# A change to a kernel

A Trainium2 kernel in raw Bass. Each change is traced through the code before it is run; then its result is given, and at the end why.

## The inputs

From the reference program:

~~~python
kernel_name = 'mk_conv_preact_d2_conv_nchw512_361ed1'
~~~

The reference program's inputs, by name, type and shape:

~~~text
x: float32 [8, 512, 32, 32]
L0_conv_Wqkv: float32 [512, 1536]
L0_conv_bqkv: float32 [1536]
L0_conv_Wout: float32 [512, 512]
L0_conv_bout: float32 [512]
L1_conv_ln_w: float32 [512]
L1_conv_ln_b: float32 [512]
L1_conv_wq: float32 [8, 64, 64]
L1_conv_wk: float32 [8, 64, 64]
L1_conv_wv: float32 [8, 64, 64]
L1_conv_w_out: float32 [512, 512]
L1_conv_b_out: float32 [512]
L1_conv_off_dw_w: float32 [64, 1, 6, 6]
L1_conv_off_dw_b: float32 [64]
L1_conv_off_pw_w: float32 [2, 64]
L1_conv_cpb_w1: float32 [128, 2]
L1_conv_cpb_b1: float32 [128]
L1_conv_cpb_w2: float32 [128, 128]
L1_conv_cpb_b2: float32 [128]
L1_conv_cpb_w3: float32 [1, 128]
L1_conv_cpb_b3: float32 [1]
~~~

## The kernel

This version passes the check below. Parts that the changes do not touch are left out, as marked.

~~~python
from contextlib import ExitStack
import concourse.bass as bass
from concourse import mybir
ALU = mybir.AluOpType
ACT = mybir.ActivationFunctionType
F32 = mybir.dt.float32
F32R = mybir.dt.float32r
BF16 = mybir.dt.bfloat16
AX = mybir.AxisListType
P = 128
B, C, HW = 8, 512, 1024
CT = C // P
HEADS, D = 8, 64
PAIRS = HEADS // 2
KT = HW // P
# ... lines 16 to 19 left out
PXT = HW // P
# ... lines 21 to 23 left out
SEG = WIN * PTS * C // 4
STEPS = PAIRS * KT
OUTS = STEPS // 2
PIECES = 4
MAXES = 12
FIRST_ROWS = 2 * C
SBUF_END = 228096
# ... lines 31 to 33 left out
def ring_uses():
    names = [("v", n, 0) for n in range(4)] + [("q", 0, 0), ("k", 0, 0), ("s", 0, 0), ("s", 1, 0)]
    def attend(j):
        return [("at", 0, j), ("at", 3, j)]
    def output(j):
        return [("av", 0, j), ("av", 3, j), ("o1", 0, j), ("o1", 1, j)]
    for i in range(B):
# ... lines 41 to 43 left out
        names += [("o0", n, i) for n in range(CT)]
# ... lines 45 to 54 left out
        elif i:
# ... lines 56 to 62 left out
def build(nc, x, wqkv, bqk, bv, wo0, bo0, lnw, lnb, lnwt, lnbt, wqT, wkT, wvT, woT, bo1, dww, dwb, pwT,
          w1T, b1, w2T, b2, w3c, b3, c_ident, c_gavg, c_gxy, c_grid, out):
    with ExitStack() as ctx:
        def sb(name, shape, dt=F32):
            return ctx.enter_context(nc.sbuf_tensor(name, shape, dt))
        def sem(name):
            return ctx.enter_context(nc.semaphore(name))
        def at(name, shape, offset, dt=F32):
            return nc.alloc_sbuf_tensor_at(name, shape, dt, offset=offset)
# ... lines 72 to 75 left out
        VB = sb("b_v", [P, C])
        BO0 = sb("b_out0", [P, CT])
        BO1 = sb("b_out1", [P, CT])
        LNW = sb("ln_w", [P, C])
        LNB = sb("ln_b", [P, C])
# ... lines 81 to 96 left out
        AT_QK = SBUF_END - 32768
        AT_XH = AT_QK - 16384
# ... lines 99 to 101 left out
        AT_PB = AT_V - 16384
        AT_PT = AT_PB - 32768
        AT_OT = AT_PT - 16384
        AT_A = AT_OT - 16384
        AT_XP = AT_A - 16384
        QK = at("qk_halves", [P, 2, 4, HW], AT_QK, F32R)
        X = at("x_image", [P, CT, HW], AT_QK)
        XH = at("x_hi", [P, CT, HW], AT_XH, F32R)
        XL = at("x_lo", [P, CT, HW], AT_XL, F32R)
        WQ = at("wqk_ring", [P, 2, 2, CT, P], AT_WQ, F32R)
        V = at("values", [P, KT, C], AT_V)
        PB = at("exps", [P, 4, HW], AT_PB)
        PT = at("exps_turned", [P, 2, 2, KT, 2 * P], AT_PT)
        OT = at("attended", [P, CT, HW], AT_OT)
# ... lines 116 to 121 stand in the diff
        WB1 = at("mlp_w1b1", [3, P], AT_PB)
        WB1R = at("mlp_w1_rest", [3, P], AT_PB + 512)
        WB1P = at("mlp_w1_parts", [3, 3, P], AT_PB + 1024, BF16)
        W2 = at("mlp_w2", [P, P], AT_PB + 2048)
        ONES = at("ones", [P, SEG * 4 // P], AT_PB + 4096, BF16)
        X2 = PB
# ... lines 128 to 141 stand in the diff
        BSR = PB[:, 0, 0:512]
        BS = PB[:, 0, 512:768].rearrange("p (b t e) -> p b t e", b=PXT, t=CT)
        PAUSE = sb("pause_dve", [P, 1])
        PW = sb("pixel_weights", [P, C])
        HAT = sb("hats", [64, 16, 8])
        BNS = sb("bn_stats", [P, CT, 2, 6])
        GST = sb("channel_stats", [P, CT, 2])
        GSS = sb("group_stats", [P, CT, 2])
        SQ = sb("mean_squares", [P, CT])
# ... lines 151 to 168 left out
        KV = sb("sampled", [P, CT, 64])
# ... lines 170 to 177 left out
        PS = ctx.enter_context(nc.psum_tensor("banks", [P, 8, 512], F32))
        BIG = PS[:, 0:4].rearrange("p (r s) n -> p r (s n)", r=2)
        TB = PS[:, 4:6]
        TB_ALL = TB.rearrange("p s n -> p (s n)")
        OB = PS[:, 6]
        MB = PS[:, 7]
        GSO = OB[:, 256:264]
        GSM = MB[:, 0:8]
        OM_ALL = PS[:, 6:8].rearrange("p s n -> p (s n)")
        rows_dram = nc.dram_tensor("mlp_rows", [ROWS, PTS, WIN * C], BF16).ap()
# ... lines 188 to 193 stand in the diff
        w_in = sem("w_in")
        w1_out = sem("w1_out")
        w1_in = sem("w1_in")
        w1_split = sem("w1_split")
        w_ready = sem("w_ready")
        full = [sem("ring_full0"), sem("ring_full1")]
        free = [sem("ring_free0"), sem("ring_free1")]
        x_in = sem("x_in")
# ... lines 202 to 207 stand in the diff
        gn_sum = sem("gn_sum")
        gn_var = sem("gn_var")
        gn_rstd = sem("gn_rstd")
        tpx_full = [sem("pixel_rows_tb_full"), sem("pixel_rows_om_full")]
        tpx_done = [sem("pixel_rows_tb_done"), sem("pixel_rows_om_done")]
        avm_full = sem("av_om_full")
        avm_done = sem("av_om_done")
        atb_full = sem("at_tb_full")
        atb_done = sem("at_tb_done")
        atm_full = sem("at_om_full")
        atm_done = sem("at_om_done")
        avb_full = sem("av_tb_full")
        avb_done = sem("av_tb_done")
        xn = sem("xn")
        xh_done = sem("xh_done")
        xl_done = sem("xl_done")
# ... lines 224 to 240 left out
        ot_done = sem("ot_done")
# ... lines 242 to 244 left out
        wo0_in = sem("wo0_in")
        wo1_in = sem("wo1_in")
        xr_in = [sem("xr_in0"), sem("xr_in1"), sem("xr_in2"), sem("xr_in3")]
        x2_out = sem("x2_out")
# ... lines 249 to 292 left out
        o1c_full = sem("o1c_full")
        o1c_done = sem("o1c_done")
        o1d_full = sem("o1d_full")
        o1d_done = sem("o1d_done")
        y_out = sem("y_out")
        dve_step = sem("dve_step")
        pool_step = sem("pool_step")
        def slot(name):
            return BIG[:, USE[name] % 2]
        def wait_full(eng, name):
            eng.wait_ge(full[USE[name] % 2], USE[name] // 2 + 1)
# ... lines 304 to 310 left out
        def freed(ins, name):
            ins.then_inc(free[USE[name] % 2], 1)
# ... lines 313 to 315 left out
        def az_window(w):
            at = AZ[w * 64:(w + 1) * 64, w * 4:w * 4 + 1]
            return bass.AP(at.tensor, at.offset, [[at.ap[0][0], 64], [C + 8, PXT], [64, 8], [1, 4]])
# ... lines 319 to 333 left out
        def _(sp):
# ... lines 335 to 345 left out
            sp.dma_start(W[:, :, 2 * C:3 * C],
                         wqkv.rearrange("(t p) n -> p t n", p=P)[:, :, 2 * C:3 * C]).then_inc(wv_raw, 16)
            sp.dma_start(W[:, :, 0:2 * C],
                         wqkv.rearrange("(t p) n -> p t n", p=P)[:, :, 0:2 * C]).then_inc(wqk_raw, 16)
            for dst, src in loads:
                sp.dma_start(dst, src).then_inc(w_in, 16)
            sp.wait_ge(zeroed, 1)
            padded = [(W3Z[:, 31:32], w3c)]
            for h in range(2):
                rows = slice(64 * h, 64 * h + 64)
                padded.append((PWZ[rows, 2 * h:2 * h + 2], pwT))
                for dst, src in ((WQB, wqT), (WKB, wkT), (WVB, wvT)):
                    padded.append((dst[rows, :, rows], src.rearrange("(t h) i o -> h i t o", h=2)[h]))
            for dst, src in padded:
                sp.dma_start(dst, src).then_inc(w_in, 16)
# ... lines 361 to 366 left out
            for w, src in enumerate((WQS, WKS)):
                sp.dma_start(wqk_dram[:, w].rearrange("c p h t m -> p c (h t m)"),
                             src[:].rearrange("p c h t m -> p c (h t m)").bitcast(F32)).then_inc(split_out, 16)
# ... lines 370 to 379 left out
            def load_wq(c, i):
                g = 2 * PAIRS * i + c
                if c < 2 and i:
                    sp.wait_ge(piece_full, (i - 1) * MAXES + (10 if c == 0 else 12))
                elif c in (2, 3) and i:
                    wait_full(sp, ("q" if c == 2 else "k", 0, i))
                elif c >= 4:
                    sp.wait_ge(piece_full, i * MAXES + (c - 4) * 2 + 2)
# ... lines 388 to 393 stand in the diff
                sp.dma_start(rc_dram[b].rearrange("m q -> q m"), RC[:, b], allow_slow_non_contiguous=True)\
                    .then_inc(rc_out[b], 16)
                sp.wait_ge(rc_out[b], i * 128 + 16 * k + 16)
                wait_after(sp, ot_done, i * OUTS + u - 1)
                for h in range(2):
                    sp.dma_start(RB[D * h:D * h + D, b],
                                 rc_dram[b, 2 * h:2 * h + 2].rearrange("m q -> (m q)").partition_broadcast(D))\
                        .then_inc(rb_in[b], 16)
            def rows_to_dram(j):
# ... lines 403 to 405 left out
                for s in range(PTS):
                    sp.dma_start(rows_dram[0:6, s].rearrange("b (o n) -> o b n", n=C), E[s:64:PTS]).then_inc(rows_out, 16)
            def load_rows(part, j):
                sp.wait_ge(rows_out, (j + 1) * 16 * PTS)
                cols = (slice(0, FIRST_ROWS), slice(FIRST_ROWS, WIN * C))[part]
                for s in range(4):
                    for d in range(3):
                        sp.dma_start(RR[32 * s + ROWS * d:32 * s + ROWS * d + ROWS, cols], rows_dram[:, s, cols])\
                            .then_inc(rows_in[part], 16)
            def load_residual(j):
                sp.wait_ge(x2_out, 64 * (j + 1))
                for t in range(CT):
# ... lines 418 to 424 stand in the diff
                    if t < 2:
                        wait_emptied(sp, ("o1", t, j))
                    else:
                        sp.wait_ge(o1c_done if t == 2 else o1d_done, j + 1)
                    sp.dma_start(yj[:, t], XR[:, t]).then_inc(y_out, 16)
            for i in range(B):
                for u in range(OUTS):
# ... lines 432 to 437 stand in the diff
                        if u in (9, 11):
                            load_wq(u // 2 - 4, i + 1)
                        if u == 10:
                            wait_full(sp, ("s", 47, i))
                            sp.dma_start(X[:], x[i + 1].rearrange("(t p) n -> p t n", p=P)).then_inc(x_in, 16)
                        if u == 12 and i:
# ... lines 444 to 450 stand in the diff
                for t in range(CT):
                    if t == CT - 1 and i:
                        wait_full(sp, ("o0", t, i))
                        load_rows(0, i - 1)
                    wait_emptied(sp, ("o0", t, i))
                    sp.dma_start(x2_dram[i, :, t], X2[:, t]).then_inc(x2_out, 16)
                if i:
                    load_rows(1, i - 1)
# ... lines 459 to 474 left out
        def _(pool):
# ... lines 476 to 480 left out
            def rstd(dst, src, n, ready, done, k):
                pool.wait_ge(ready, k)
                pool.tensor_tensor(dst, src, NEGHALF[:, 0:n], ALU.pow).then_inc(done, 1)
            link(pool.memset(NEGHALF[:], -0.5))
            rstd(GRS[:], GVE[:], CT, gn_var, gn_rstd, 1)
            for i in range(B):
# ... lines 487 to 490 left out
                if i:
                    wait_full(pool, ("o0", CT - 1, i))
# ... lines 493 to 495 left out
                wait_full(pool, ("tc", CT - 1, i))
                for r in range(PXT):
                    ins = pool.tensor_tensor(XP[:, r], XP[:, r], LNW[:], ALU.mult)
                link(ins)
                for r in range(PXT):
                    ins = pool.tensor_tensor(XP[:, r], XP[:, r], LNB[:], ALU.add)
                ins.then_inc(xp_affine, 1)
            pool.wait_ge(o1d_full, B - 1)
# ... lines 504 to 510 stand in the diff
                for n in range(2):
# ... lines 512 to 519 stand in the diff
            def project_halves(dst, weights, c, ks):
                for k in ks:
                    for a, half in ((0, XH), (0, XL), (1, XH)):
                        mm = pe.matmul(dst, weights[:, a, k], half[:, k, c:c + 512], start=(k == 0 and a == 0 and half is XH),
                                       stop=(k == CT - 1 and a == 1))
                return mm
            def first_pair(w, i):
                name = ("k" if w else "q", 0, i)
                if i:
# ... lines 529 to 533 left out
                for c in (0, 512):
                    mm = project_halves(slot(name)[:, c:c + 512], WQ[:, w] if i else (WQS, WKS)[w][:, 0], c, range(CT))
                filled(mm, name)
            def scores(n, i):
# ... lines 538 to 543 left out
                elif j == 0:
                    pe.wait_ge(piece_free, (i * 3 + p) * PIECES)
                for c in range(2):
                    for a, b in ((0, 2), (0, 3), (1, 2)):
                        for h in range(2):
                            rows = slice(D * h, D * h + D)
                            mm = pe.matmul(slot(("s", 2 * n + h, i))[:, 512 * c:512 * c + 512],
# ... lines 551 to 555 left out
            def turn(n, h, i):
# ... lines 557 to 563 left out
                for kt in range(KT):
                    mm = pe.transpose(TB[:, kt // 4, kt % 4 * P:kt % 4 * P + P],
                                      PB[:, 2 * h + n % 2, kt * P:(kt + 1) * P], IDENT[:])
                mm.then_inc(t_full, 1)
            def value_product(u, half, i):
                p = u // 4
                if half == 0:
                    pe.wait_ge(t_free[0], i * STEPS + 2 * u + 2)
                    pe.wait_ge(t_free[1], i * STEPS + 2 * u + 2)
                    wait_after(pe, ot_done, i * OUTS + u)
                    if u == 0 and i:
                        pe.wait_ge(off_done, i)
                for kt in range(4 * half, 4 * half + 4):
# ... lines 577 to 580 left out
                if half == 1:
# ... lines 582 to 590 left out
            def group_sums(k, dst, after=0):
                pe.wait_ge(gn_in, k)
                wait_after(pe, vz_done, after)
                pe.matmul(dst, GAVG[:], GST[:].rearrange("p t s -> p (t s)"), start=True, stop=True,
                          skip_group_check=True).then_inc(gn_sum, 1)
            def values(n, i):
                if n == 0:
                    pe.wait_ge(xl_done, i * CT + CT)
# ... lines 599 to 601 left out
                for s in range(2):
                    tt = 2 * n + s
                    for k in range(CT):
                        for half, a in ((XH, 0), (XH, 1), (XL, 0)):
                            mm = pe.matmul(slot(("v", n, i))[:, 512 * s:512 * s + 512], half[:, k, P * tt:P * tt + P],
                                           WV[:, a, k], start=(k == 0 and half is XH and a == 0),
                                           stop=(k == CT - 1 and half is XL))
# ... lines 609 to 666 left out
            def pixels(n, i):
# ... lines 668 to 675 left out
                dst = (TB_ALL, OM_ALL)[n % 2] if i else slot(("tp", n, i))
                for s in range(2):
                    for t in range(CT):
                        mm = pe.transpose(dst[:, 512 * s + P * t:512 * s + P * (t + 1)],
# ... lines 680 to 684 left out
            def channel(t, i):
                pe.wait_ge(xp_done, i + 1)
                wait_free(pe, ("tc", t, i))
                for r in range(PXT):
                    mm = pe.transpose(slot(("tc", t, i))[:, P * r:P * (r + 1)], XP[:, r, P * t:P * (t + 1)], IDENT[:])
                filled(mm, ("tc", t, i))
            def queries(i):
                for t in range(CT):
                    wait_free(pe, ("lq", t, i))
                    wait_emptied(pe, ("tc", t, i))
                    for n in range(2):
                        mm = pe.matmul(slot(("lq", t, i))[:, 512 * n:512 * n + 512], WQB[:, t],
                                       A[:, t, 512 * n:512 * n + 512], start=True, stop=True)
                    filled(mm, ("lq", t, i))
            def mlp(j, i):
                def mlp1_unit(u):
                    for w in range(2):
                        rows = slice(32 * (2 * (u % 2) + w), 32 * (2 * (u % 2) + w) + 3 * ROWS)
                        mm = pe.matmul(slot(("h1", u, j))[:, 512 * w:512 * w + 512], W1R[rows],
                                       RR[rows, C * (u // 2):C * (u // 2) + C], start=True, stop=True)
                    filled(mm, ("h1", u, j))
                def mlp1(v):
                    if v * C == FIRST_ROWS:
# ... lines 708 to 732 left out
                for u in range(2):
                    wait_free(pe, ("h1", u, j))
                    mlp1_unit(u)
                    if i is not None:
                        pixels(u, i)
                if i is not None:
# ... lines 739 to 744 left out
                if i is not None:
# ... lines 746 to 756 left out
                if i is not None:
# ... lines 758 to 766 left out
            def attend(j):
                pe.wait_ge(az_done, j * 2 + 2)
                for t in range(CT):
                    if t in (0, 3):
                        wait_free(pe, ("at", t, j))
                    dst = slot(("at", t, j)) if t in (0, 3) else (TB_ALL if t == 1 else OM_ALL)
                    for r in range(PXT):
                        c0 = (r * CT + t) * P
                        mm = pe.transpose(dst[:, P * r:P * r + P], AZ[:, c0:c0 + P], IDENT[:])
                    if t in (0, 3):
                        filled(mm, ("at", t, j))
                    else:
                        mm.then_inc(atb_full if t == 1 else atm_full, 1)
            def apply_values(j):
                for t in range(CT):
                    if t in (0, 3):
                        wait_emptied(pe, ("at", t, j))
                    else:
                        pe.wait_ge(atb_done if t == 1 else atm_done, j + 1)
                    if t in (0, 3):
                        wait_free(pe, ("av", t, j))
                    dst = slot(("av", t, j)) if t in (0, 3) else (TB_ALL if t == 1 else OM_ALL)
                    for n in range(2):
                        mm = pe.matmul(dst[:, 512 * n:512 * n + 512], VZ[:, t],
                                       AT[:, t, 512 * n:512 * n + 512], start=True, stop=True)
                    if t in (0, 3):
                        filled(mm, ("av", t, j))
                    else:
                        mm.then_inc(avb_full if t == 1 else avm_full, 1)
                pe.wait_ge(wo1_in, 16 * (j + 1))
            def applied(n, k, j):
                if n == 0 and k in (1, 2):
                    pe.wait_ge(avb_done if k == 1 else avm_done, j + 1)
# ... lines 800 to 817 stand in the diff
            pe.wait_ge(v_split, 2)
            for n in range(4):
                values(n, 0)
            first_pair(0, 0)
            first_pair(1, 0)
            pe.wait_ge(w_in, 16 * N_LOADS)
            pe.wait_ge(w_ready, 1)
            pe.wait_ge(w1_in, 64)
            scores(0, 0)
            for i in range(B):
                for n in range(STEPS):
# ... lines 829 to 833 left out
                    if n >= 2 and n % 2 == 0:
                        for half in range(2):
                            value_product(n // 2 - 1, half, i)
# ... lines 837 to 861 left out
                    if i and n == 27:
                        similarities(0, i - 1)
                    if i and n == 28:
                        similarities(1, i - 1)
                    if i and n == 30:
                        sampled_values(i - 1)
                for half in range(2):
                    value_product(OUTS - 1, half, i)
                if i + 1 < B:
# ... lines 871 to 877 stand in the diff
                if i + 1 < B:
                    values(3, i + 1)
                if i:
                    mlp(i - 1, i)
                else:
                    for n in range(4):
                        pixels(n, i)
                    first_pair(0, 1)
                    first_pair(1, 1)
# ... lines 887 to 923 left out
        def _(act):
            def high(name, part, first, i, done):
                wait_full(act, (name, 0, i))
                act.activation(QK[:, 0, part], slot((name, 0, i)), ACT.Identity,
# ... lines 928 to 934 left out
            def exp(n, h, i):
                m = 2 * n + h
                act.wait_ge(mx, i * TILES + m + 1)
                if n == 0 and i:
                    act.wait_ge(x2_out, 64 * i)
                if n >= 2:
                    act.wait_ge(t_full, i * TILES + m - 3)
                freed(act.activation(PB[:, 2 * h + n % 2], slot(("s", m, i)), ACT.Exp, bias=NM[:, m:m + 1],
                                     accum_out=SS[:, m:m + 1]), ("s", m, i))
            def copy_turned(n, i):
                act.wait_ge(t_full, i * TILES + 2 * n + 1)
                if n % 2 == 0 and n >= 4:
                    act.wait_ge(av_full, i * OUTS + n // 2 - 1)
# ... lines 948 to 950 left out
                act.activation(PT[:, n // 2 % 2, 0, :, P * j:P * j + P],
                               TB.rearrange("p s (k q) -> p (s k) q", k=4), ACT.Copy).then_inc(t_free[0], 1)
# ... lines 953 to 959 left out
            def keep_sampled(f, j):
                act.wait_ge(kvt_full, 2 * j + f + 1)
                act.activation(PW[:], MB, ACT.Copy).then_inc(kvt_done, 1)
            def keep_similarities(f, j):
                act.wait_ge(simt_full, 2 * j + f + 1)
                act.activation(PW[:], MB, ACT.Copy).then_inc(simt_done, 1)
# ... lines 966 to 975 left out
            def mlp(j, i):
                def relu1(u):
# ... lines 978 to 980 left out
                    act.activation(h1_hi_half(u), slot(("h1", u, j)), ACT.Relu).then_inc(h1_hi, 1)
                for n in range(2):
                    relu1(n)
                    if i is not None:
                        act.wait_ge(tpx_full[0], 2 * (i - 1) + n + 1)
                        act.activation(XP[:, 4 * n:4 * n + 2].rearrange("p b c -> p (b c)"), TB_ALL,
                                       ACT.Copy).then_inc(tpx_done[0], 1)
                act.wait_ge(x2_out, 64 * min(j + 2, B))
                for u in range(UNITS):
# ... lines 990 to 997 left out
                    if i is not None and 14 <= u < 22:
# ... lines 999 to 1006 left out
            def query(t, i):
                wait_full(act, ("lq", t, i))
                freed(act.activation(A[:, t], slot(("lq", t, i)), ACT.Copy), ("lq", t, i))
            def attend(j):
                wait_full(act, ("at", 0, j))
                for a in range(4):
                    ins = act.activation(raster(AT[:, 0])[:, a], windowed(slot(("at", 0, j)))[:, a], ACT.Copy)
                freed(ins, ("at", 0, j))
                act.wait_ge(atm_full, j + 1)
                for a in range(4):
# ... lines 1017 to 1026 stand in the diff
            act.wait_ge(wv_raw, 16)
            for t in range(2):
                act.activation(WV[:, 0, 2 * t:2 * t + 2], W[:, 2 * t:2 * t + 2, 2 * C:3 * C], ACT.Copy)\
                    .then_inc(v_split_hi, 1)
            for t in range(CT):
                x_high(t, 0)
            act.wait_ge(q_scaled, 1)
            for t in range(CT):
                for w, dst in enumerate((WQS, WKS)):
                    act.activation(dst[:, :, 0, t], W[:, t, C * w:C * w + C].rearrange("p (c m) -> p c m", m=P),
                                   ACT.Copy).then_inc(qk_split_hi, 1)
# ... lines 1038 to 1041 left out
            for i in range(B):
                for h in range(2):
                    exp(0, h, i)
                for n in range(STEPS):
# ... lines 1046 to 1054 left out
                        x_high(2 * (n - 28), i + 1)
                        x_high(2 * (n - 28) + 1, i + 1)
                    if n == 0:
                        high_piece(0, i)
                    if piece_of(n + 1):
                        high_piece(n + 1, i)
                    if i and n == 0:
                        gelu(i - 1)
                    if i and n == 1:
# ... lines 1064 to 1070 stand in the diff
                                             scale=GRS[:, t:t + 1], bias=GNB[:, t:t + 1])
                    ins.then_inc(gnorm_act, 1)
                for n in ((0, 2) if not i else ()):
                    wait_full(act, ("tp", n, i))
                    freed(act.activation(XP[:, 2 * n:2 * n + 2].rearrange("p b c -> p (b c)"), slot(("tp", n, i)),
                                         ACT.Copy), ("tp", n, i))
                if i:
                    mlp(i - 1, i)
                    bias_rows(i - 1)
# ... lines 1080 to 1084 left out
                for t in (1, 3):
                    wait_full(act, ("tc", t, i))
                    freed(act.activation(A[:, t], slot(("tc", t, i)), ACT.Identity, scale=LNWT[:, t:t + 1],
# ... lines 1088 to 1114 left out
        def _(dve):
# ... lines 1116 to 1127 left out
            def split_values():
                for t in range(2):
                    dve.wait_ge(v_split_hi, t + 1)
                    dve.tensor_tensor(WV[:, 1, 2 * t:2 * t + 2], W[:, 2 * t:2 * t + 2, 2 * C:3 * C],
                                      WV[:, 0, 2 * t:2 * t + 2].bitcast(F32), ALU.subtract).then_inc(v_split, 1)
            def split_keys():
                for t in range(CT):
                    for w, dst in enumerate((WQS, WKS)):
                        dve.wait_ge(qk_split_hi, 2 * t + w + 1)
                        dve.tensor_tensor(dst[:, :, 1, t], W[:, t, C * w:C * w + C].rearrange("p (c m) -> p c m", m=P),
                                          dst[:, :, 0, t].bitcast(F32), ALU.subtract).then_inc(qk_split, 1)
            def group_parts(src, t):
                for s in range(2):
                    ins = dve.bn_stats(BNS[:, t, s], src[:, t, 512 * s:512 * s + 512])
# ... lines 1142 to 1150 left out
            def group_variance(k, src):
                dve.wait_ge(gn_sum, k)
                link(dve.tensor_copy(GSS[:].rearrange("p t s -> p (t s)"), src))
                link(dve.tensor_tensor(SQ[:], GSS[:, :, 0], GSS[:, :, 0], ALU.mult))
                link(dve.tensor_tensor(GVE[:], GSS[:, :, 1], SQ[:], ALU.subtract))
                dve.tensor_scalar(GVE[:], GVE[:], 0.0, GN_EPS, ALU.max, ALU.add).then_inc(gn_var, 1)
            def normalise(t):
                dve.tensor_scalar(X[:, t], X[:, t], GSS[:, t, 0:1], GRS[:, t:t + 1], ALU.subtract, ALU.mult)\
                    .then_inc(xn, 1)
            def x_low(t, i):
                dve.wait_ge(xh_done, i * CT + t + 1)
                dve.tensor_tensor(XL[:, t], X[:, t], XH[:, t].bitcast(F32), ALU.subtract).then_inc(xl_done, 1)
            def add_value_bias(n, i):
                wait_full(dve, ("v", n, i))
                if n == 0 and i:
                    dve.wait_ge(av_full, i * OUTS)
                freed(dve.tensor_tensor(V[:, 2 * n:2 * n + 2], slot(("v", n, i)).rearrange("p (s c) -> p s c", s=2),
                                        VB[:].unsqueeze(1).broadcast_to([P, 2, C]), ALU.add), ("v", n, i))
            def low(name, part, first_b, i, hi):
                dve.wait_ge(hi, i + 1)
                wait_full(dve, (name, 0, i))
                freed(dve.scalar_tensor_tensor(out=QK[:, 0, part + 1], in0=slot((name, 0, i)),
                                               scalar=BQK[:, first_b:first_b + 1],
                                               in1=QK[:, 0, part].bitcast(F32),
                                               op0=ALU.add, op1=ALU.subtract), (name, 0, i))
            def low_piece(n, i):
# ... lines 1177 to 1179 left out
                dve.scalar_tensor_tensor(out=QK[:, p % 2, part + 1, c:c + 512], in0=MB,
                                         scalar=BQK[:, first_b + p:first_b + p + 1],
                                         in1=QK[:, p % 2, part, c:c + 512].bitcast(F32),
                                         op0=ALU.add, op1=ALU.subtract).then_inc(piece_free, 1)
            def row_max(m, i):
                wait_full(dve, ("s", m, i))
                dve.tensor_reduce(NM[:, m:m + 1], slot(("s", m, i)), AX.X, ALU.max, negate=True).then_inc(mx, 1)
            def copy_turned(n, i):
                dve.wait_ge(t_full, i * TILES + 2 * n + 2)
                if n % 2 == 0 and n >= 4:
                    dve.wait_ge(av_full, i * OUTS + n // 2 - 1)
# ... lines 1191 to 1201 left out
            def outputs(u, i):
                dve.wait_ge(rb_in[u % 2], i * 256 + 32 * (u // 2) + 32)
                dve.wait_ge(av_full, i * OUTS + u + 1)
                if u == 8 and i:
                    dve.wait_ge(rows_out, 16 * PTS * i)
                dve.tensor_tensor(OT[:, u // 4, 256 * (u % 4):256 * (u % 4) + 256], OB[:, 0:256], RB[:, u % 2],
                                  ALU.mult).then_inc(ot_done, 1)
            def residual(t, i):
                wait_full(dve, ("o0", t, i))
                dve.wait_ge(xr_in[t], x_loads(i))
                ins = dve.scalar_tensor_tensor(out=X2[:, t], in0=slot(("o0", t, i)), scalar=BO0[:, t:t + 1],
                                               in1=XR[:, t], op0=ALU.add, op1=ALU.add)
                freed(ins, ("o0", t, i))
                wait_emptied(dve, ("o0", t, i))
            def window(a, i):
                for t in (0, 2):
                    ins = dve.tensor_scalar(windowed(A[:, t])[:, a], raster(X2[:, t])[:, a], GSS[:, t, 0:1],
                                            GRS[:, t:t + 1], ALU.subtract, ALU.mult)
                ins.then_inc(gnorm_dve, 1)
            def pixel_rows(n, i):
                dve.wait_ge(tpx_full[1], 2 * (i - 1) + n // 2 + 1)
                dve.tensor_copy(XP[:, 2 * n:2 * n + 2].rearrange("p b c -> p (b c)"), OM_ALL).then_inc(tpx_done[1], 1)
            def row_stats(r, i):
                if r % 2 == 0 and i:
                    dve.wait_ge(tpx_done[r // 2 % 2], 2 * (i - 1) + r // 4 + 1)
                elif r % 2 == 0:
# ... lines 1228 to 1237 left out
                dve.wait_ge(ln_rstd, i + 1)
                dve.scalar_tensor_tensor(out=LSH[:], in0=LMV[:, :, 0], scalar=-1.0, in1=LRS[:], op0=ALU.mult,
                                         op1=ALU.mult).then_inc(ln_ready, 1)
            def affine(t, i):
                wait_full(dve, ("tc", t, i))
                freed(dve.tensor_scalar(A[:, t], slot(("tc", t, i)), LNWT[:, t:t + 1], LNBT[:, t:t + 1], ALU.mult, ALU.add),
                      ("tc", t, i))
            def convolve(n, i):
                oy, ox = n // 2, n % 2
                q = A[:].rearrange("p t (u y x) -> p (t u) y x", y=8, x=8)[:, :, 3 * oy:3 * oy + 5, 3 * ox:3 * ox + 5]
                w = CW[:].rearrange("p (y x) -> p y x", y=6)[:, 1 - oy:6 - oy, 1 - ox:6 - ox]
                prod = PROD.rearrange("p (u y x) -> p u y x", y=5, x=5)
                link(dve.tensor_tensor(prod, q, w.unsqueeze(1).broadcast_to([P, 64, 5, 5]), ALU.mult))
                ins = dve.tensor_reduce(T4[:].rearrange("p (u o) -> p u o", o=4)[:, :, n],
                                        PROD.rearrange("p (u e) -> p u e", e=25), AX.X, ALU.add)
                if n == 3:
                    ins.then_inc(conv_done, 1)
                else:
                    link(ins)
            grid = GRID[:].rearrange("p (a b) -> p a b", a=2)
            def sample_points(j):
                dve.wait_ge(off_done, j + 1)
                link(dve.scalar_tensor_tensor(out=VXY[:], in0=OFF[:], scalar=4.0, in1=GXY[:], op0=ALU.mult, op1=ALU.add))
                link(dve.tensor_scalar(VXY[:], VXY[:], 2.0, 1.0, ALU.mult, ALU.subtract))
                link(dve.tensor_scalar(IXY[:], VXY[:], 1.0, 8.0, ALU.add, ALU.mult))
                link(dve.tensor_scalar(IXY[:], IXY[:], 1.0, 0.5, ALU.subtract, ALU.mult))
            def log_inputs(j):
                pos = LNI[:, 0].rearrange("p (a b) -> p a b", b=8)
                link(dve.tensor_tensor(pos, grid[:, 1:2].broadcast_to([64, 16, 8]),
                                       VXY[:].unsqueeze(2).broadcast_to([64, 16, 8]), ALU.subtract))
                link(dve.tensor_scalar(LNI[:, 1], LNI[:, 0], -1.0, 0.0, ALU.mult, ALU.max))
                dve.tensor_scalar(LNI[:, 0], LNI[:, 0], 0.0, None, ALU.max).then_inc(log_in, 1)
            def hats(j):
                link(dve.tensor_tensor(HAT[:], grid[:, 0:1].broadcast_to([64, 16, 8]),
                                       IXY[:].unsqueeze(2).broadcast_to([64, 16, 8]), ALU.subtract))
# ... lines 1273 to 1279 left out
            def log_split(j):
                dve.wait_ge(log_out, j + 1)
                link(dve.tensor_tensor(FR[:], LNO[:, 0], LNO[:, 1], ALU.subtract))
                link(dve.tensor_copy(FP[:, 0], FR[:]))
                link(dve.tensor_tensor(FR[:], FR[:], FP[:, 0], ALU.subtract))
                link(dve.tensor_copy(FP[:, 1], FR[:]))
                link(dve.tensor_tensor(FR[:], FR[:], FP[:, 1], ALU.subtract))
                link(dve.tensor_copy(FP[:, 2], FR[:]))
            def log_row(part, o, j):
                f = FP[:, part].rearrange("p (g o e) -> p g o e", o=2, e=8)
                src = f[:, :, o].unsqueeze(2 if o == 0 else 3).broadcast_to([64, 8, 8, 8])
                dve.tensor_copy(E[:, 2 * part + o].rearrange("p (g y x) -> p g y x", y=8, x=8), src).then_inc(e_done, 1)
            def weights_turned(j):
                dve.wait_ge(pw_turned, j + 1)
                for g in range(2):
                    src = MB[64 * g:64 * g + 64].rearrange("p (t z b u e) -> p z b t u e", t=CT, z=2, b=PXT, u=2)[:, 0]
                    for w in range(2):
                        c0 = 8 * w + 4 * g
                        ins = dve.tensor_copy(WT[64 * w:64 * w + 64, :, :, c0:c0 + 4], src[:, :, :, w])
                ins.then_inc(wt_done, 1)
            def sampled(f, j):
                dve.wait_ge(kv_full, 2 * j + f + 1)
                for g in range(2):
                    src = MB[64 * g:64 * g + 64].rearrange("p (b t z u h e) -> p z t b u h e", b=4, t=CT, z=2, u=2, h=2)[:, 0]
                    dst = KV[64 * g:64 * g + 64].rearrange("p t (b u e) -> p t b u e", b=PXT, u=2)[:, :, 4 * f:4 * f + 4]
                    for w in range(2):
                        ins = dve.tensor_copy(dst[:, :, :, w], src[:, :, :, w, g])
# ... lines 1307 to 1328 left out
            def mlp(j, i):
                def low1(u):
                    dve.wait_ge(h1_hi, j * UNITS + u + 1)
                    freed(dve.scalar_tensor_tensor(out=h1_lo_half(u), in0=slot(("h1", u, j)), scalar=0.0,
                                                   in1=h1_hi_half(u).bitcast(F32), op0=ALU.max, op1=ALU.subtract),
                          ("h1", u, j))
                for n in range(2):
                    low1(n)
                    if i is not None:
                        pixel_rows(2 * n + 1, i)
                dve.wait_ge(x2_out, 64 * min(j + 2, B))
                for u in range(UNITS):
# ... lines 1341 to 1348 left out
                    if i is not None:
# ... lines 1350 to 1357 left out
            def bias_softmax(j):
                dve.wait_ge(bt_full, j + 1)
                for g in range(2):
                    src = TB[64 * g:64 * g + 64, 0].rearrange("p (t j u) -> p u t j", j=4, u=32)
                    for w in range(2):
                        ins = dve.tensor_copy(BS[64 * w:64 * w + 64, :, :, 4 * g:4 * g + 4], src[:, w:WIN:2])
# ... lines 1364 to 1368 left out
                dve.tensor_tensor(sm, sm, SMX[:].unsqueeze(2).broadcast_to([P, 64, 4]), ALU.subtract).then_inc(sm_in, 1)
# ... lines 1370 to 1376 left out
                                      SMS[rows].rearrange("p (b g) -> p b g", b=PXT).unsqueeze(3)
                                      .broadcast_to([64, PXT, 8, 4]), ALU.mult).then_inc(az_done, 1)
            def attend(j):
                dve.wait_ge(atb_full, j + 1)
                for a in range(4):
                    ins = dve.tensor_copy(raster(AT[:, 1])[:, a], windowed(TB_ALL)[:, a])
                ins.then_inc(atb_done, 1)
                wait_full(dve, ("at", 3, j))
                for a in range(4):
# ... lines 1386 to 1395 stand in the diff
                    wait_full(dve, ("o1", t, j))
                else:
                    dve.wait_ge(o1c_full if t == 2 else o1d_full, j + 1)
                dve.wait_ge(xr_in[t], x2_loads(j))
                ins = dve.scalar_tensor_tensor(out=XR[:, t], in0=src, scalar=BO1[:, t:t + 1], in1=XR[:, t],
                                               op0=ALU.add, op1=ALU.add)
                if t < 2:
                    freed(ins, ("o1", t, j))
# ... lines 1404 to 1417 left out
            dve.tensor_scalar(W[:, :, 0:C], W[:, :, 0:C], D ** -0.5, None, ALU.mult).then_inc(q_scaled, 1)
# ... lines 1419 to 1423 left out
            link(dve.tensor_tensor(WB1R[:], WB1[:], WB1P[:, 0], ALU.subtract))
            link(dve.tensor_copy(WB1P[:, 1], WB1R[:]))
            link(dve.tensor_tensor(WB1[:], WB1R[:], WB1P[:, 1], ALU.subtract))
            dve.tensor_copy(WB1P[:, 2], WB1[:]).then_inc(w1_split, 1)
            link(dve.tensor_copy(W2H[:], W2[:]))
            dve.tensor_tensor(W2L[:], W2[:], W2H[:].bitcast(F32), ALU.subtract).then_inc(w_ready, 1)
# ... lines 1430 to 1435 left out
            for i in range(B):
                for n in range(STEPS):
# ... lines 1438 to 1474 left out
                    if n % 2:
                        recips(n // 2, i)
                        if n >= 3:
                            outputs(n // 2 - 1, i)
# ... lines 1479 to 1486 left out
                        low_piece(n + 1, i)
                    if i and n == 2:
                        sample_points(i - 1)
                    if i and n == 3:
                        log_inputs(i - 1)
                    if i and n == 4:
                        hats(i - 1)
                    if i and n == 5:
# ... lines 1495 to 1504 stand in the diff
                group_channels(ins)
                group_variance(min(2 * i + 3, 2 * B), GSM)
                if i + 1 < B:
                    add_value_bias(2, i + 1)
                dve.wait_ge(gn_rstd, min(2 * i + 3, 2 * B))
                dve.scalar_tensor_tensor(out=GNB[:], in0=GSS[:, :, 0], scalar=-1.0, in1=GRS[:], op0=ALU.mult,
                                         op1=ALU.mult).then_inc(gn2_ready, 1)
                for a in range(4):
# ... lines 1513 to 1515 left out
                if not i:
                    for n in (1, 3):
                        wait_full(dve, ("tp", n, i))
                        freed(dve.tensor_copy(XP[:, 2 * n:2 * n + 2].rearrange("p b c -> p (b c)"),
                                              slot(("tp", n, i))), ("tp", n, i))
# ... lines 1521 to 1577 left out
def kernel(**inputs):
# ... lines 1579 to 1592 left out
    arrays = {
        "x": f["x"].reshape(B, C, HW),
        "wqkv": f["L0_conv_Wqkv"],
        "bqk": tiles(bqkv[:2 * C]),
        "bv": np.ascontiguousarray(bqkv[2 * C:]),
        "wo0": f["L0_conv_Wout"],
# ... lines 1599 to 1606 left out
        "woT": np.ascontiguousarray(f["L1_conv_w_out"].T),
# ... lines 1608 to 1623 left out
    args = {n: nc.dram_tensor(f"in_{n}", a.shape, F32, kind="ExternalInput").ap() for n, a in arrays.items()}
    args["out"] = nc.dram_tensor("out", (B, C, HW), F32, kind="ExternalOutput").ap()
    build(nc, **args)
    r = run_bass_kernel_spmd(nc, [{f"in_{n}": a for n, a in arrays.items()}], core_ids=[0])
    return r.results[0]["out"].reshape(B, C, 32, 32)
~~~

## The check

Each version is built for the chip and then run in the instruction-level simulator with its race detector on. The run must end, and the outputs must be finite and agree with the reference within bounds. A version can fail by a data race, a semaphore race, a deadlock, NaN or inf, wrong values, a read of memory that it has not written, or a refusal by the build. The simulator fills memory that was never written with NaN and refuses most reads of bytes that still belong to an earlier tile.

## Change 1, to the kernel above

~~~diff
--- before.py
+++ after.py
@@ -116,6 +116,14 @@
         A = at("normed", [P, CT, HW], AT_A)
         XP = at("pixels", [P, PXT, C], AT_XP)
         WV = at("wv_halves", [P, 2, CT, C], AT_XP, F32R)
+        OTH = at("attended_hi", [P, CT, HW], AT_QK, F32R)
+        OTL = at("attended_lo", [P, CT, HW], AT_OT, F32R)
+        OLH = at("applied_hi", [P, CT, HW], AT_PT, F32R)
+        OLL = at("applied_lo", [P, CT, HW], AT_QK + 16384, F32R)
+        WO0 = at("wo0_halves", [P, 2, CT, C], AT_PT, F32R)
+        WO1 = at("wo1_halves", [P, 2, CT, C], AT_OT, F32R)
+        WOR = at("wo_raw", [P, CT, C], AT_OT + 8192)
+        WOS = at("wo_split", [P, 2, CT, C], AT_A, F32R)
         W = at("w_qkv", [P, CT, 3 * C], AT_PT)
         WQS = at("wq_split", [P, PAIRS, 2, CT, P], AT_A, F32R)
         WKS = at("wk_split", [P, PAIRS, 2, CT, P], AT_OT, F32R)
@@ -128,14 +136,11 @@
         H2 = PB
         AT = PB
         PT_LO = PT[:, 0].rearrange("p h t q -> p (h t q)")
-        WO0 = PT_LO[:, 0:2048].rearrange("p (t c) -> p t c", t=CT)
         AZ = PT_LO
-        OL = PT_LO.rearrange("p (t q) -> p t q", t=CT)
         XR = PT[:, 1].rearrange("p h t q -> p (h t q)").rearrange("p (t q) -> p t q", t=CT)
         OT_ALL = OT[:].rearrange("p t q -> p (t q)")
         RR = OT_ALL.bitcast(BF16)
-        WO1 = OT_ALL[:, 0:2048].rearrange("p (t c) -> p t c", t=CT)
-        PROD = OT_ALL[:, 2048:3648]
+        PROD = PB[:, 0:2].rearrange("p a n -> p (a n)")[:, 0:1600]
         E = OT_ALL[0:64, 2048:3584].bitcast(BF16).rearrange("p (b c) -> p b c", b=6)
         LNI = OT_ALL[0:64, 3584:3840].rearrange("p (a b) -> p a b", a=2)
         LNO = OT_ALL[0:64, 3840:4096].rearrange("p (a b) -> p a b", a=2)
@@ -188,6 +193,7 @@
         w1_dram = nc.dram_tensor("mlp_w1_dram", [3, ROWS, P], BF16).ap()
         rc_dram = nc.dram_tensor("recips_dram", [2, 4, P], F32).ap()
         wqk_dram = nc.dram_tensor("wqk_split", [PAIRS, 2, P, 2, CT, P], F32).ap()
+        wo_dram = nc.dram_tensor("wo_split_dram", [2, P, 2, CT, C], F32).ap()
         wv_dram = nc.dram_tensor("wv_split", [P, 2, CT, C], F32).ap()
         x2_dram = nc.dram_tensor("x2_dram", [B, P, CT, HW], F32).ap()
         zeroed = sem("zeroed")
@@ -202,6 +208,13 @@
         x0_in = [sem("x0_in0"), sem("x0_in1"), sem("x0_in2"), sem("x0_in3")]
         gavg_in = sem("gavg_in")
         b_scaled = sem("b_scaled")
+        wo_raw = sem("wo_raw_in")
+        wo_hi = sem("wo_hi")
+        wo_lo = sem("wo_lo")
+        wo_out = sem("wo_out")
+        ot_hi = sem("ot_hi")
+        ot_split = sem("ot_split")
+        al_hi = sem("al_hi")
         wv_raw = sem("wv_raw_in")
         wqk_raw = sem("wqk_raw_in")
         gn_in = sem("gn_in")
@@ -388,6 +401,8 @@
                 sp.dma_start(WQ[:, g % 2].bitcast(F32), wqk_dram[c // 2, c % 2]).then_inc(wq_in[g % 2], 16)
             load_wq(2, 0)
             load_wq(3, 0)
+            wait_full(sp, ("k", 0, 0))
+            sp.dma_start(WOR[:], wo0.rearrange("(t p) n -> p t n", p=P)).then_inc(wo_raw, 16)
             def recips_around(u, i):
                 b, k = u % 2, u // 2
                 sp.wait_ge(rc_done, i * OUTS + u + 1)
@@ -418,7 +433,8 @@
                     sp.dma_start(XR[:, t], x2_dram[j, :, t]).then_inc(xr_in[t], 16)
             def load_wo1(j):
                 sp.wait_ge(l3_done, j * WIN + WIN)
-                sp.dma_start(WO1, woT.rearrange("(t p) n -> p t n", p=P)).then_inc(wo1_in, 16)
+                sp.wait_ge(wo_out, 32)
+                sp.dma_start(WO1[:].bitcast(F32), wo_dram[1]).then_inc(wo1_in, 16)
             def store(j):
                 yj = out[j].rearrange("(t p) n -> p t n", p=P)
                 for t in range(CT):
@@ -432,6 +448,11 @@
                     recips_around(u, i)
                     if u == 5 and i:
                         rows_to_dram(i - 1)
+                    if u in (2, 6) and not i:
+                        sp.wait_ge(wo_lo, 1 if u == 2 else 2)
+                        sp.dma_start(wo_dram[0 if u == 2 else 1], WOS[:].bitcast(F32)).then_inc(wo_out, 16)
+                    if u == 2 and not i:
+                        sp.dma_start(WOR[:], woT.rearrange("(t p) n -> p t n", p=P)).then_inc(wo_raw, 16)
                     if u in (1, 3, 5, 7):
                         load_wq(4 + u // 2, i)
                     if i + 1 < B:
@@ -444,7 +465,8 @@
                             sp.wait_ge(kvt_full, 2 * i)
                             sp.dma_start(WV[:].bitcast(F32), wv_dram).then_inc(wv_in, 16)
                 sp.wait_ge(av_full, i * OUTS + OUTS - 1)
-                sp.dma_start(WO0, wo0.rearrange("(t p) n -> p t n", p=P)).then_inc(wo0_in, 16)
+                sp.wait_ge(wo_out, 16)
+                sp.dma_start(WO0[:].bitcast(F32), wo_dram[0]).then_inc(wo0_in, 16)
                 sp.wait_ge(av_full, i * OUTS + OUTS)
                 for t in range(CT):
                     sp.dma_start(XR[:, t], x[i].rearrange("(t p) n -> p t n", p=P)[:, t]).then_inc(xr_in[t], 16)
@@ -504,7 +526,7 @@
             pool.memset(AZ, 0.0).then_inc(az_zero, 1)
         @block.tensor
         def _(pe):
-            def project(name, weights, n0, moving, dst=None, needs=None):
+            def project(name, weights, n0, hi, lo, dst=None, needs=None):
                 if dst is None:
                     wait_free(pe, name)
                     dst = slot(name)
@@ -512,8 +534,10 @@
                     for k in range(CT):
                         if needs:
                             needs(n, k, name[2])
-                        mm = pe.matmul(dst[:, 512 * n:512 * n + 512], weights[:, k, n0:n0 + P],
-                                       moving[:, k, 512 * n:512 * n + 512], start=(k == 0), stop=(k == CT - 1))
+                        for a, half in ((0, hi), (1, hi), (0, lo)):
+                            mm = pe.matmul(dst[:, 512 * n:512 * n + 512], weights[:, a, k, n0:n0 + P],
+                                           half[:, k, 512 * n:512 * n + 512], start=(k == 0 and a == 0 and half is hi),
+                                           stop=(k == CT - 1 and half is lo))
                 if name in USE:
                     filled(mm, name)
                 return mm
@@ -800,18 +824,16 @@
                 elif n == 0:
                     wait_emptied(pe, ("av", k, j))
             def attended(n, k, i):
-                if n == 0 and k == 0:
-                    pe.wait_ge(ot_done, i * OUTS + 12)
-                elif k == CT - 1:
-                    pe.wait_ge(ot_done, i * OUTS + 14 + 2 * n)
+                if n == 0:
+                    pe.wait_ge(ot_split, CT * i + k + 1)
             def output(t, j):
                 if t < 2:
-                    project(("o1", t, j), WO1, P * t, OL, needs=applied if t == 0 else None)
+                    project(("o1", t, j), WO1, P * t, OLH, OLL, needs=applied if t == 0 else None)
                 elif t == 2:
-                    project(None, WO1, P * t, OL, OM_ALL).then_inc(o1c_full, 1)
+                    project(None, WO1, P * t, OLH, OLL, OM_ALL).then_inc(o1c_full, 1)
                 else:
                     pe.wait_ge(bs_done, j + 1)
-                    project(None, WO1, P * t, OL, TB_ALL).then_inc(o1d_full, 1)
+                    project(None, WO1, P * t, OLH, OLL, TB_ALL).then_inc(o1d_full, 1)
             pe.wait_ge(gavg_in, 16)
             group_sums(1, GSM)
             pe.wait_ge(v_split_hi, 2)
@@ -871,7 +893,7 @@
                     values(1, i + 1)
                 pe.wait_ge(wo0_in, 16 * (i + 1))
                 for t in range(CT):
-                    project(("o0", t, i), WO0, P * t, OT, needs=attended if t == 0 else None)
+                    project(("o0", t, i), WO0, P * t, OTH, OTL, needs=attended if t == 0 else None)
                 if i + 1 < B:
                     values(2, i + 1)
                 group_sums(min(2 * i + 3, 2 * B), GSM, i)
@@ -1017,10 +1039,24 @@
                     ins = act.activation(raster(AT[:, 2])[:, a], windowed(OM_ALL)[:, a], ACT.Copy)
                 ins.then_inc(atm_done, 1)
             def apply_values(j):
-                wait_full(act, ("av", 0, j))
-                freed(act.activation(OL[:, 0], slot(("av", 0, j)), ACT.Copy), ("av", 0, j))
-                act.wait_ge(avm_full, j + 1)
-                act.activation(OL[:, 2], OM_ALL, ACT.Copy).then_inc(avm_done, 1)
+                for t in range(CT):
+                    if t in (0, 3):
+                        wait_full(act, ("av", t, j))
+                        src = slot(("av", t, j))
+                    else:
+                        act.wait_ge(avb_full if t == 1 else avm_full, j + 1)
+                        src = TB_ALL if t == 1 else OM_ALL
+                    act.activation(OLH[:, t], src, ACT.Copy).then_inc(al_hi, 1)
+            def wo_high(k):
+                act.wait_ge(wo_raw, 16 * (k + 1))
+                if k:
+                    act.wait_ge(wo_out, 16 * k)
+                act.activation(WOS[:, 0], WOR[:], ACT.Copy).then_inc(wo_hi, 1)
+            def attended_high(t, i):
+                act.wait_ge(ot_done, i * OUTS + 4 * (t + 1))
+                if t == 0 and i + 1 < B:
+                    act.wait_ge(xl_done, (i + 2) * CT)
+                act.activation(OTH[:, t], OT[:, t], ACT.Copy).then_inc(ot_hi, 1)
             def x_high(t, i):
                 act.wait_ge(xn, i * CT + t + 1)
                 act.activation(XH[:, t], X[:, t], ACT.Copy).then_inc(xh_done, 1)
@@ -1064,7 +1100,13 @@
                         tanh(i - 1)
                     if i and n == 4:
                         log(i - 1)
+                    if not i and n in (4, 10):
+                        wo_high(n // 10)
+                for t in range(CT):
+                    attended_high(t, i)
                 act.wait_ge(gn2_ready, i + 1)
+                if not i:
+                    act.wait_ge(wo_out, 32)
                 for a in range(4):
                     for t in (1, 3):
                         ins = act.activation(windowed(A[:, t])[:, a], raster(X2[:, t])[:, a], ACT.Identity,
@@ -1386,10 +1428,20 @@
                     ins = dve.tensor_copy(raster(AT[:, 3])[:, a], windowed(slot(("at", 3, j)))[:, a])
                 freed(ins, ("at", 3, j))
             def apply_values(j):
-                dve.wait_ge(avb_full, j + 1)
-                dve.tensor_copy(OL[:, 1], TB_ALL).then_inc(avb_done, 1)
-                wait_full(dve, ("av", 3, j))
-                freed(dve.tensor_copy(OL[:, 3], slot(("av", 3, j))), ("av", 3, j))
+                for t in range(CT):
+                    dve.wait_ge(al_hi, CT * j + t + 1)
+                    src = slot(("av", t, j)) if t in (0, 3) else (TB_ALL if t == 1 else OM_ALL)
+                    ins = dve.tensor_tensor(OLL[:, t], src, OLH[:, t].bitcast(F32), ALU.subtract)
+                    if t in (0, 3):
+                        freed(ins, ("av", t, j))
+                    else:
+                        ins.then_inc(avb_done if t == 1 else avm_done, 1)
+            def wo_low(k):
+                dve.wait_ge(wo_hi, k + 1)
+                dve.tensor_tensor(WOS[:, 1], WOR[:], WOS[:, 0].bitcast(F32), ALU.subtract).then_inc(wo_lo, 1)
+            def attended_low(t, i):
+                dve.wait_ge(ot_hi, CT * i + t + 1)
+                dve.tensor_tensor(OTL[:, t], OT[:, t], OTH[:, t].bitcast(F32), ALU.subtract).then_inc(ot_split, 1)
             def result(t, j):
                 src = slot(("o1", t, j)) if t < 2 else (OM_ALL if t == 2 else TB_ALL)
                 if t < 2:
@@ -1495,10 +1547,18 @@
                         log_split(i - 1)
                     if i and 6 <= n < 12:
                         log_row((n - 6) // 2, (n - 6) % 2, i - 1)
+                    if not i and n in (4, 10):
+                        wo_low(n // 10)
+                for t in range(CT - 1):
+                    attended_low(t, i)
                 if i + 1 < B:
                     add_value_bias(0, i + 1)
+                outputs(OUTS - 1, i)
+                attended_low(CT - 1, i)
+                if i + 1 < B:
                     add_value_bias(1, i + 1)
-                outputs(OUTS - 1, i)
+                if not i:
+                    dve.wait_ge(wo_out, 32)
                 for t in range(CT):
                     residual(t, i)
                     ins = group_parts(X2, t)
~~~

### Trace

1. The hunks in order.
- Hunk 1: new views. OTH is at AT_QK; OTL and WO1 are at AT_OT; OLH and WO0 are at AT_PT; OLL is at AT_QK+16384; WOR is at AT_OT+8192; WOS is at AT_A.
- Hunk 2: WO0, OL and WO1 leave PT_LO and OT_ALL. PROD moves from `OT_ALL[:, 2048:3648]` to the first 1600 floats of PB.
- Hunks 3, 4: DRAM tensor wo_dram; semaphores wo_raw, wo_hi, wo_lo, wo_out, ot_hi, ot_split, al_hi.
- Hunks 5 to 8 (SP): load WOR twice, store WOS twice, load WO0 and WO1 from wo_dram.
- Hunks 9 to 12 (PE): `project` runs three products per k; `attended` waits on ot_split.
- Hunks 13, 14 (ACT): OLH, `wo_high`, `attended_high`, and a wait on wo_out 32.
- Hunks 15, 16 (DVE): OLL, `wo_low`, `attended_low`; `outputs(OUTS - 1, i)` moves ahead of the second value bias.

2. Sizes. WO0, WO1 and WOS are 2·4·512·4 = 16384 bytes; WOR is 8192, ending exactly at the end of OT; OTH, OTL, OLH and OLL are 16384 each. QK is 32768, so OTH is QK[:,0] and OLL is QK[:,1]. No total grows, since every view lies over an old buffer. The dtypes follow WQS/WKS: ACT rounds into F32R, and DVE subtracts a bitcast copy. Each DVE subtraction in `apply_values` has one PSUM input, which is legal.

3. Weight split, image 0. Does the first WOR load hit WKS while it is read? `wait_full(sp, ("k", 0, 0))` puts it after the projection that reads WKS. The lines that wait on split_out are left out, but load_wq(2,0) and load_wq(3,0) read wqk_dram, which both split stores fill, and they come first.
ACT at n=4 waits wo_raw 16, then writes WOS[:,0]; DVE waits wo_hi 1, writes WOS[:,1], and raises wo_lo to 1. SP at u=2 waits wo_lo 1, stores, and then reloads WOR. Both readers of WOR have finished, because wo_lo follows wo_hi.
At n=10 ACT waits wo_raw 32 and wo_out 16, so WOS is free. SP at u=6 waits wo_lo 2 and wo_out reaches 32. Each DMA on either semaphore is issued after the earlier one has completed, so the counts cannot be met by a mixture.

4. Does the second WOR meet outputs? WOR covers OT[:,2:4]. The first writer there is outputs(8) at n=19 on DVE; wo_low(1) ran on DVE at n=10 after wo_hi 2. It is ordered: SP waits wo_lo 2 at u=6, and outputs(8) waits on rb_in, which SP's later loads raise. A is first overwritten after `wait_ge(wo_out, 32)` on both ACT and DVE.

5. OTH over X. X for image i+1 lies in the same bytes as OTH. attended_high(0) waits `xl_done, (i + 2) * CT`: for i=0 that is 8, all of image 1's low halves, and x_low is the last use of X after x_high. For i=7 no X is loaded; ACT has by then consumed every score, so QK[:,0] is free. Later `high` writes QK[:,0] only after first_pair is full, and PE queues that after the o0 products. The Trainium skill states that matmuls complete in program order.

6. Tail cycle? DVE runs attended_low 0..2, needing ot_hi, which needs ot_done 12 and xl_done; both exist after the loop. Then add_value_bias(0) needs PE values(0) and, by its own av_full wait, value_product(15), which needs ot_done 15 from n=31. Then outputs(15), ACT attended_high(3), attended_low(3), and bias(1). PE has issued values(1) before o0, so v1 fills. o0 waits ot_split 4i+1 to 4i+4. No cycle appears.

7. OTL is written over OT element for element by one instruction, after ACT's read (ot_hi). RR lands there only after o0's last product is full. This is ordered.

8. WO0 over PT[:,0]: av_full 15 means u=14, the last even unit, has been read. WO1 over all of OT: it loads after l3_done, once RR is used. LNI, now under WO1, is written at n=3 after outputs(0) waited av_full. If `output` comes before that matmul on PE, WO1's readers have finished too; the PE call itself is left out.

9. OLH/OLL: al_hi runs 4j+1 to 4j+4. DVE reads PSUM after ACT has finished, so the two never read a bank together. avb_done, avm_done or the slot release follows DVE. AZ, under OLH, was fully transposed before any av product.

10. PROD. It is now PB[:,0:2], which is also X2[:,0:2], AT[:,0:2], H2, BS and exps. `convolve(n, i)` writes it with `dve.tensor_tensor(prod, ...)`, and no wait was added. What orders that write after the DMA `sp.dma_start(x2_dram[i, :, t], X2[:, t]).then_inc(x2_out, 16)`, which reads the same bytes?
For i≥1, DVE's mlp(i-1, i) waits `x2_out, 64 * min(j + 2, B)`, so image i's store is complete if convolve(i) follows it.
For i=0 there is no mlp. The printed x2_out waits that concern image 0's store are exp(0,h,1), load_residual(0) and the MLP of image 1. The DMA's completion is visible through x2_out; wait_emptied on o0 says only that DVE wrote X2.

11. Can exp(0,0,1) supply the order? It waits x2_out 64, then writes PB[:,0]. It starts once mx is raised by row_max(0,1). If convolve(0) precedes that row_max on DVE, it is not behind the x2_out wait. If it follows, exp writes PB[:,0] while PROD is written, with no printed order between them. sample_points(0) at n=2 needs off_done, which rests on conv_done, so convolve(0) cannot be late. Both placements leave a pair unordered on the printed lines. The convolve call and its neighbouring waits are left out; an unseen x2_out wait would close it, but the old PROD in OT had no need of one.

12. Forecast. The split weights, OTH over X and the reordered tail are closed by their semaphores. The weakest place is PROD in PB at image 0, where X2's store to DRAM and the convolution's scratch share bytes without a visible wait. The DMA would normally finish long before, so values would survive, but the race detector would report the pair. A data race is the likelier result, with a hidden wait as the main way to a pass.

Verdict before the run: it fails with a data race (chance of passing: 42 in 100).

### Result

The version failed with a data race.

~~~text
RaceCondition: Single-core race (core 0)
WRITE(exps_55) without proper synchronization with prior op READ(exps_55) that updates x2_out to 16, but this WRITE only waited on x2_out >= 0. The prior op is SDMA packets on HWDGE queue of SP (qSPDynamicHW) engines 0,1,2,3,4,5,6,7,8,9,10,11,12,13,14,15 (#114 on engine 0).
Prior Instruction I-262 :  SP DMACopy wait:S[ring_free0]>=37 out=[dt.float32@x2_dram_set:[[4096, 128], [1, 1024]]] in=[dt.float32@exps_55_set:[[4096, 128], [1, 1024]]] queue=qSPDynamicHW mode=Copy oob_is_err=True cce_op=AluOpType.bypass single_packet=False ant_dge_precooked=True  update:S[x2_out]+=16
Current Instruction I-28504 : DVE TensorTensor wait:S[ring_free1]>=46 out=[dt.float32@exps_55_set:[[4096, 128], [1, 1600]]] in=[dt.float32@normed_58_set:[[4096, 128], [64, 64], [8, 5], [1, 5]], dt.float32@conv_w_set+7:[[36, 128], [0, 64], [6, 5], [1, 5]]] op=AluOpType.mult  update:S[dve_step]++1
~~~

## Trying a fix

Steps 10 and 11 found it. I-262 is image 0's first X2 store, reading exps_55 and raising x2_out to 16. I-28504 is convolve's 1600-float multiply into PROD: its ring_free1 wait proves no completion of that store, hence x2_out >= 0. Convolve must wait for all four stores.

~~~diff
--- before.py
+++ after.py
@@ -1286,4 +1286,6 @@
                       ("tc", t, i))
             def convolve(n, i):
+                if n == 0:
+                    dve.wait_ge(x2_out, 64 * (i + 1))
                 oy, ox = n // 2, n % 2
                 q = A[:].rearrange("p t (u y x) -> p (t u) y x", y=8, x=8)[:, :, 3 * oy:3 * oy + 5, 3 * ox:3 * ox + 5]
~~~

Four stores of 16 give 64 per image, so the count covers every read of X2 before PROD is written; at image 7 it is 512, which is reached. SP needs nothing from convolve to issue the stores, so no cycle appears. Image 1's stores follow the wait through DVE's residuals. The remaining risk is PB's other users, AT, BS and exp(0, h, i + 1), whose order against convolve rests on left-out calls. Chance of passing: 66 in 100.

The patched version passed the check.

The run confirms that waiting for all four stores before the first write to PROD cures the fault; it was not run on a chip. The patch keeps PROD in PB and gives up the overlap of image 0's convolution with those stores. The forecast's "the count covers every read of X2" is too wide: x2_out counts SP's stores alone, while `group_parts` and ACT's `windowed(A[:, t])` line also read X2.

## Why change 1 failed

The Trainium skill gives the rule: engines are unsynchronized, and only a DMA's full semaphore count shows that its data has landed. Here the bytes at stake are the DMA's source: before that count is reached, the store may not have read them yet. Before the change PROD lay in OT, which the X2 stores do not read. A chip has the same unordered pair; if the copy is late, x2_dram receives convolution products that load_residual reads back. That harm is not run.

The trace in hindsight. Step 10 decided it: PROD on X2, image 0 without the mlp wait. Its count holds: 64·min(j+2, B) with j = i-1 gives 64·(i+1).

Steps 10 and 11 rested on left-out lines, the convolve call and its neighbouring waits; the message shows that no x2_out wait closed the pair. Step 8 rested on the unprinted PE call of `output`.

Step 11's second suspicion, exp(0,0,1) against PROD, is absent from the message. The patched version adds no direct order between those two and draws no report, so other lines likely order them.

To carry over. When a scratch buffer moves onto bytes that a DMA stores to DRAM, look for a wait on that DMA's completion semaphore that is ordered before the first scratch write, on the writing engine or on one that it has waited for, and check the first loop trip separately where the guarding call is skipped.
